# A change to a kernel

A Trainium2 kernel in raw Bass. Each change is traced through the code before it is run; then its result is given, and at the end why.

## The inputs

From the reference program:

~~~python
kernel_name = 'mk_seq_preln_d1_jaxref_r4_28f100'
_drawn_inputs = setup_inputs
def setup_inputs(seed: int=0):
    np.random.seed(seed)
    _w = jnp.asarray
    def _L0_attn_setup():
        import jax, jax.numpy as jnp
        import numpy as np
        D = 512
        EPS = 1e-05
        def _hgrn_scan(a, b):
            def comb(c1, c2):
                a1, b1 = c1
                a2, b2 = c2
                return (a1 * a2, b1 * a2 + b2)
            _, h = jax.lax.associative_scan(comb, (a, b), axis=1)
            return h
        key = jax.random.key(seed)
        ks = jax.random.split(key, 6)
        B, T = (4, 1024)
        gain = 2 ** (-2.5)
        scale = gain * np.sqrt(6.0 / (D + D))
        def w(k):
            return jax.random.uniform(k, (D, D), jnp.float32, -scale, scale)
        return {'hidden_states': jax.random.normal(ks[0], (B, T, D), jnp.float32), 'Wi': w(ks[1]), 'Wf': w(ks[2]), 'Wg': w(ks[3]), 'Wo': w(ks[4]), 'g_norm_weight': jnp.ones((D,), jnp.float32)}
    _L0_attn_in = _L0_attn_setup()
    def _L0_ffn_setup():
        import jax, jax.numpy as jnp
        import numpy as np
        B_, S_, H_, O_ = (4, 512, 512, 512)
        E_, R_ = (8, 16)
        LORA_ALPHA = 16.0
        key = jax.random.key(seed)
        ks = jax.random.split(key, 5)
        x = jax.random.normal(ks[0], (B_, S_, H_), dtype=jnp.float32)
        W = jax.random.normal(ks[1], (O_, H_), dtype=jnp.float32) * 0.02
        gate_w = jax.random.normal(ks[2], (E_, H_), dtype=jnp.float32) * 0.02
        A = jax.random.normal(ks[3], (E_, R_, H_), dtype=jnp.float32) * 0.02
        B = jax.random.normal(ks[4], (E_, O_, R_), dtype=jnp.float32) * 0.02
        return {'x': x, 'W': W, 'gate_w': gate_w, 'A': A, 'B': B}
    _L0_ffn_in = _L0_ffn_setup()
    _d = {'L0_attn_hidden_states': _L0_attn_in['hidden_states'], 'L0_attn_Wi': _L0_attn_in['Wi'], 'L0_attn_Wf': _L0_attn_in['Wf'], 'L0_attn_Wg': _L0_attn_in['Wg'], 'L0_attn_Wo': _L0_attn_in['Wo'], 'L0_attn_g_norm_weight': _L0_attn_in['g_norm_weight'], 'L0_ffn_W': _L0_ffn_in['W'], 'L0_ffn_gate_w': _L0_ffn_in['gate_w'], 'L0_ffn_A': _L0_ffn_in['A'], 'L0_ffn_B': _L0_ffn_in['B']}
    _x0 = _d['L0_attn_hidden_states']
    _d['L0_attn_hidden_states'] = jax.random.normal(jax.random.fold_in(jax.random.key(seed), 1), (2, 2048, 512), dtype=_x0.dtype)
    del _x0
    return _d
def setup_inputs(seed=0):
    import zlib
    import numpy as np
    out = dict(_drawn_inputs(seed))
    spreads = {'L0_attn_g_norm_weight': (1.0, 0.6)}
    factors = {'L0_attn_Wf': 4.79}
    for name, (base, spread) in spreads.items():
        noise = np.random.default_rng([zlib.crc32(name.encode()), seed]).standard_normal(out[name].shape)
        drawn = base * np.exp(spread * noise) if base else spread * noise
        out[name] = jnp.asarray(drawn.astype(out[name].dtype))
    for name, factor in factors.items():
        out[name] = (out[name] * factor).astype(out[name].dtype)
    return out
~~~

## The kernel

This version passes the check below. Parts that the changes do not touch are left out, as marked.

~~~python
from collections import namedtuple
from contextlib import ExitStack
import concourse.bass as bass
from concourse import mybir
Block = namedtuple("Block", "j par tb")
def hgrn_lora_moe(nc, x_in, xT_in, gn_in, wproj_in, wo_in, wffn_in, wb_in, out):
    F32, F32R, U32 = mybir.dt.float32, mybir.dt.float32r, mybir.dt.uint32
    ALU, ACT = mybir.AluOpType, mybir.ActivationFunctionType
    P = 128
    NSEQ, SEQ, D = x_in.shape
    NT = 4
    TOK = NT * P
    NBLK = NSEQ * SEQ // TOK
    NK = D // P
    ER = wb_in.shape[0]
    FW = wffn_in.shape[2]
    E = FW - D - ER
    R = ER // E
    HALF = FW // 2
    REST = D - HALF
    EPS, ALPHA = 1e-5, 16.0
    PROJ = 3 * NK * P
    QF, QI, QG = range(3)
    x_v = x_in.rearrange("b (t n p) d -> b t p n d", n=NT, p=P)
    xT_v = xT_in.rearrange("b (k p) (t m) -> b t p k m", p=P, m=TOK)
    stats_row = nc.dram_tensor("stats_row", [2 * NT, P], F32).ap()
    out_v = out.rearrange("b (t n p) d -> b t n p d", n=NT, p=P)
    ctx = ExitStack()
    with ctx:
        def sb(name, shape, dt=F32):
            return ctx.enter_context(nc.sbuf_tensor(name, shape, dt))
        def pb(name):
            return ctx.enter_context(nc.psum_tensor(name, [P, 512], F32))
        def sem(name):
            return ctx.enter_context(nc.semaphore(name))
# ... lines 36 to 56 left out
        decay = sb("decay", [P, TOK])
        inject = sb("inject", [P, TOK])
        value = sb("value", [P, TOK])
        gate = sb("gate", [P, TOK])
        o = sb("o", [P, TOK])
        osum = sb("osum", [P, TOK])
        carry = sb("carry", [P, NSEQ, NK])
        h = sb("h", [P, NT, ER + E])
        top = sb("top", [P, NT, 8])
        topi = sb("topi", [P, NT, 8], U32)
        gap = sb("gap", [P, NT])
        topw = sb("topw", [P, NT, 2])
        pick = sb("pick", [P, NT, 2, E])
        wmat = sb("wmat", [P, NT, E])
        hw = sb("hw", [P, NT, ER])
        hwT_h = sb("hwT_h", [ER, TOK], F32R)
        hwT_l = sb("hwT_l", [ER, TOK], F32R)
        bn1, ve1 = sb("bn1", [P, NT, 6]), sb("ve1", [P, NT])
        SQ = 32
        stats1, stats1T = sb("stats1", [P, SQ]), sb("stats1T", [P, SQ])
        mv1 = stats1[:, 0:2 * NT].rearrange("p (n s) -> p n s", s=2)
        bn2, mv2, ve2, rstd2 = (sb(n, s) for n, s in (("bn2", [P, NT, 6]), ("mv2", [P, NT, 2]), ("ve2", [P, NT]), ("rstd2", [P, NT])))
        ms, rr = sb("ms", [P, NT]), sb("rr", [P, NT])
        ident = sb("ident", [P, P])
        ones = sb("ones", [P, 1])
        minus_half = sb("minus_half", [P, NT])
        expert_no = sb("expert_no", [P, E])
        bank = [pb(n) for n in ("psum_f", "psum_i", "psum_g")]
        tp = [pb("psum_t0"), pb("psum_t1")]
        main = [pb(f"psum_m{i}") for i in range(3)]
        def main_e1(n):
            return main[n % 3]
        def main_e2(n):
            return main[(NT + n) % 3]
        def main_c(n):
            return main[(2 * NT + n) % 3]
        def first(b, j):
            return isinstance(b.j, int) and b.j == j
        def wo_bank(b, n):
            return tp[0] if first(b, 0) and n == NT - 1 else main_c(n)
        T1_FIRST = [tp[1], tp[0], main[0], main[1]]
        def tile_of(featT, n):
            return featT[:, :, n * P:(n + 1) * P]
        def by_chunk(psum):
            return psum[:, :].rearrange("p (k t) -> p k t", t=P)
        s_x = [sem("x_seq0_loaded"), sem("x_seq1_loaded")]
        s_xt = [sem(f"x_tile{n}_loaded") for n in range(NT)]
        s_gn = sem("gn_loaded")
        s_xT = sem("xT_loaded")
        s_row, s_bc = sem("stats_row_stored"), sem("stats_broadcast")
        s_out = [sem("out0_stored"), sem("out1_stored")]
        s_const = sem("constants_made")
        s_ident = sem("ident_zeroed")
        s_gnw = sem("wo_scaled")
        s_table = sem("sigmoid_table_loaded")
        s_whi, s_wlo, s_wlo_pool = sem("weights_hi"), sem("weights_lo"), sem("weights_lo_by_pool")
        s_proj = [sem("f_done"), sem("i_done"), sem("g_done")]
        s_t1, s_t2, s_hwt = sem("t1_done"), sem("t2_done"), sem("hwt_done")
        s_e1, s_e2, s_rms, s_c = sem("e1_done"), sem("e2_done"), sem("rms_done"), sem("c_done")
        s_decay, s_inject, s_value, s_gate = sem("decay_ready"), sem("inject_ready"), sem("value_ready"), sem("gate_ready")
        s_sq, s_oghi = sem("osq_ready"), sem("og_hi")
        s_t1hi, s_t2hi, s_hwhi = sem("t1_hi"), sem("t2_hi"), sem("hw_hi")
        s_h, s_topw = sem("h_copied"), sem("topw_ready")
        s_u, s_v, s_scan, s_carry = sem("silu_i"), sem("scan_input"), sem("scan_done"), sem("carry_saved")
        s_w, s_og, s_oglo, s_osum = sem("silu_g"), sem("og_ready"), sem("og_lo"), sem("osum_ready")
        s_t1lo, s_t2lo, s_hwlo = sem("t1_lo"), sem("t2_lo"), sem("hw_lo")
        s_x1w, s_top, s_topi, s_gap = sem("x1_rest"), sem("top_ready"), sem("topi_ready"), sem("gap_ready")
        s_eq, s_pick, s_wmat, s_hw = sem("eq_ready"), sem("pick_ready"), sem("wmat_ready"), sem("hw_ready")
        s_ob, s_ms, s_x1 = sem("out_ready"), sem("ms_ready"), sem("x1_ready")
        s_bn1, s_mv1, s_ve1, s_xn1 = sem("bn1_done"), sem("mv1_done"), sem("ve1_ready"), sem("xn1_ready")
        s_st0, s_stT = sem("stats1_zeroed"), sem("stats_transposed")
        s_cen, s_xnT = sem("xT_centred"), sem("xnT_ready")
# ... lines 129 to 131 left out
        def flow(eng, step):
            step(None, Block(0, 0, 0), Block(1, 1, 0))
            with eng.Fori(0, (NBLK - 2) // 2) as k:
                step(Block(2 * k, 0, k), Block(2 * k + 1, 1, k), Block(2 * k + 2, 0, k + 1))
                step(Block(2 * k + 1, 1, k), Block(2 * k + 2, 0, k + 1), Block(2 * k + 3, 1, k + 1))
            step(Block(NBLK - 2, 0, NBLK // 2 - 1), Block(NBLK - 1, 1, NBLK // 2 - 1), None)
        LAST = Block(NBLK - 1, 1, NBLK // 2 - 1)
        def out_tile(b, n):
            return x1[:, n, :] if b is LAST else outb[:, n % 2, :]
        AREAS = [ap[:, :, :].rearrange("p n d -> p (n d)") for ap in (x1, x[1], xT, outb, xn)]
        GROUPS = []
        def flat(ap):
            return ap.rearrange("p k n -> p (k n)")
        def group(area, src, hi, lo, at=0):
            GROUPS.append((src, AREAS[area][:, at:at + src.shape[1]], hi, lo, area))
        QW = NK * P
# ... lines 148 to 158 left out
        AFTER = {G3: 2, G_WO: G3}
        s_stage = [sem(f"weights{g}_loaded") for g in range(len(GROUPS))]
        BY_POOL = (0, G_FFN0, G_WO, G_FFN1, G_B)
        block = ctx.enter_context(nc.Block())
        @block.sync
        def _(sp):
            def load_x(b):
                sp.dma_start(x[b.par][:, :, :], x_v[b.par, b.tb]).then_inc(s_x[b.par], 16)
            def load_xT(b):
                sp.dma_start(xT[:, :, :], xT_v[b.par, b.tb]).then_inc(s_xT, 16)
            def broadcast_stats(b):
                sp.wait_ge(s_stT, b.j)
                for q in range(P // SQ):
                    sp.dma_start(stats_row[:, q * SQ:(q + 1) * SQ], stats1T[q * SQ:q * SQ + 2 * NT, :]).then_inc(s_row, 16)
                sp.wait_ge(s_row, P // SQ * 16 * b.j)
                sp.dma_start(stats_bc[:, :, :, :].rearrange("p n s t -> p (n s t)"),
                             stats_row.rearrange("c t -> (c t)").partition_broadcast(P)).then_inc(s_bc, 16)
            def store_out(b):
                for n in range(NT):
                    sp.wait_ge(s_ob, NT * b.j + n + 1)
                    sp.dma_start(out_v[b.par, b.tb, n], out_tile(b, n)).then_inc(s_out[n % 2], 16)
            def load_x_tile(n):
                sp.dma_start(x[0][:, n, :], x_v[0, 0][:, n, :]).then_inc(s_xt[n], 16)
            def load_group(g):
                if g in AFTER:
                    sp.wait_ge(s_wlo, AFTER[g])
                sp.dma_start(GROUPS[g][1], GROUPS[g][0]).then_inc(s_stage[g], 16)
            load_x_tile(0)
            load_x_tile(1)
# ... lines 188 to 190 left out
            for g in (1, 2, G1, G2):
                load_group(g)
            sp.dma_start(gn[:, :], gn_in).then_inc(s_gn, 16)
            load_group(G_B)
            load_group(G3)
            sp.wait_ge(s_t1, NT)
            load_group(G_FFN0)
            sp.wait_ge(s_wlo, G1)
            load_x(Block(1, 1, 0))
            sp.wait_ge(s_wlo, G2)
            load_xT(Block(1, 1, 0))
            load_group(G_WO)
            sp.wait_ge(s_wlo_pool, 2)
            load_group(G_FFN1)
            def step(prev, now, nxt):
                if prev is not None and nxt is not None:
                    sp.wait_ge(s_x1, NT * now.j)
                    load_x(nxt)
                    sp.wait_ge(s_t1lo, NK * now.j + NK)
                    load_xT(nxt)
                if nxt is not None:
                    broadcast_stats(nxt)
                if prev is not None:
                    store_out(prev)
            flow(sp, step)
            store_out(LAST)
            for i in range(2):
                sp.wait_ge(s_out[i], NBLK * NT // 2 * 16)
        @block.gpsimd
        def _(pool):
            nc.gpsimd.memset(ident[:, :], 0.0).then_inc(s_ident, 1)
            pool.wait_ge(s_ident, 1)
            nc.gpsimd.affine_select(out=ident[:, :], in_=ident[:, :], compare_op=ALU.not_equal, fill=1.0,
                                    base=0, pattern=[[-1, P]], channel_multiplier=1).then_inc(s_const, 1)
            nc.gpsimd.memset(ones[:, :], 1.0).then_inc(s_const, 1)
            nc.gpsimd.memset(minus_half[:, :], -0.5).then_inc(s_const, 1)
            for e in range(E):
                nc.gpsimd.memset(expert_no[:, e:e + 1], float(e)).then_inc(s_const, 1)
            pool.wait_ge(s_const, 3)
            def norm1(b):
                pool.wait_ge(s_ve1, 2 * b.j + NT)
                nc.gpsimd.tensor_tensor(mv1[:, :, 1], ve1[:, :], minus_half[:, :], ALU.pow).then_inc(s_rstd1, 1)
            def centre(b):
                pool.wait_ge(s_bc, 16 * b.j)
                pool.wait_ge(s_xT, 16 * b.j)
                for k in range(NK):
                    part = xT[:, k, :].rearrange("p (n t) -> p n t", t=P)
                    nc.gpsimd.tensor_tensor(part, part, stats_bc[:, :, 0, :], ALU.subtract).then_inc(s_cen, 1)
            def split_weights(g):
                _, raw, hi, lo, _ = GROUPS[g]
                if g == G_WO:
                    pool.wait_ge(s_stage[g], 16)
                    pool.wait_ge(s_gn, 16)
                    for k in range(NK):
                        part = raw[:, k * D:(k + 1) * D]
                        nc.gpsimd.tensor_scalar(part, part, gn[:, k:k + 1], 1.0, ALU.mult, ALU.mult).then_inc(s_gnw, 1)
                    pool.wait_ge(s_gnw, NK)
                pool.wait_ge(s_whi, g + 1)
                nc.gpsimd.tensor_tensor(lo, raw, hi.bitcast(F32), ALU.subtract).then_inc(s_wlo_pool, 1)
            for n in range(NT):
                pool.wait_ge(s_ve1, n + 1)
                nc.gpsimd.tensor_tensor(mv1[:, n, 1:2], ve1[:, n:n + 1], minus_half[:, 0:1],
                                        ALU.pow).then_inc(s_rstd1, 1)
# ... lines 254 to 257 left out
            def step(prev, now, nxt):
                if nxt is not None:
                    norm1(nxt)
                if prev is None:
                    split_weights(G_FFN1)
                    split_weights(G_B)
                if nxt is not None:
                    centre(nxt)
                pool.wait_ge(s_ms, now.j + 1)
                nc.gpsimd.tensor_tensor(rr[:, :], ms[:, :], minus_half[:, :], ALU.pow).then_inc(s_rr, 1)
                for n in range(NT):
                    pool.wait_ge(s_ve2, NT * now.j + n + 1)
                    nc.gpsimd.tensor_tensor(rstd2[:, n:n + 1], ve2[:, n:n + 1], minus_half[:, 0:1],
                                            ALU.pow).then_inc(s_rstd2, 1)
            flow(pool, step)
        @block.scalar
        def _(act):
            def split_weights(g):
                _, raw, hi, _, _ = GROUPS[g]
                if g == G_WO:
                    act.wait_ge(s_gnw, NK)
                else:
                    act.wait_ge(s_stage[g], 16)
                nc.scalar.activation(hi, raw, ACT.Copy).then_inc(s_whi, 1)
            def first_t1_hi(n):
                act.wait_ge(s_t1, n + 1)
                nc.scalar.activation(tile_of(xnT_h, n), by_chunk(T1_FIRST[n]), ACT.Copy).then_inc(s_t1hi, 1)
            def t1_hi(now, b, k):
                if k == 0:
                    act.wait_ge(s_proj[QG], NK * now.j + NK)
                act.wait_ge(s_xnT, NK * (b.j - 1) + k + 1)
                nc.scalar.activation(xnT_h[:, k, :], xT[:, k, :], ACT.Copy).then_inc(s_t1hi, 1)
            def t2_hi(b, n):
                act.wait_ge(s_t2, NT * b.j + n + 1)
                nc.scalar.activation(tile_of(x2T_h, n), by_chunk(tp[n % 2]), ACT.Copy).then_inc(s_t2hi, 1)
            def forget(b, c):
                act.wait_ge(s_proj[QF], NK * b.j + c + 1)
                if not (first(b, 0) and c == 0):
                    act.wait_ge(s_scan, NK * b.j + c)
                if c > 1:
                    act.wait_ge(s_osum, (NK - 1) * b.j + c - 1)
                elif c == 0 and not first(b, 0):
                    act.wait_ge(s_osum, (NK - 1) * b.j)
                nc.scalar.activation(decay[:, :], bank[QF][:, :], ACT.Sigmoid).then_inc(s_decay, 1)
                nc.scalar.activation(inject[:, :], bank[QF][:, :], ACT.Sigmoid, scale=-1.0).then_inc(s_inject, 1)
            def put(b, c):
                act.wait_ge(s_proj[QI], NK * b.j + c + 1)
                nc.scalar.activation(value[:, :], bank[QI][:, :], ACT.Sigmoid).then_inc(s_value, 1)
            def output_gate(b, c):
                act.wait_ge(s_proj[QG], NK * b.j + c + 1)
                if not (first(b, 0) and c == 0):
                    act.wait_ge(s_oglo, NK * b.j + c)
                nc.scalar.activation(gate[:, :], bank[QG][:, :], ACT.Sigmoid).then_inc(s_gate, 1)
            def square(b, c):
                act.wait_ge(s_scan, NK * b.j + c + 1)
                if c == 0:
                    if not first(b, 0):
                        act.wait_ge(s_rms, b.j)
                    dst = osum
                else:
                    dst = inject
                nc.scalar.activation(dst[:, :], o[:, :], ACT.Square).then_inc(s_sq, 1)
            def og_hi(b, c):
                act.wait_ge(s_og, NK * b.j + c + 1)
                if c == 0 and not first(b, 0):
                    act.wait_ge(s_c, NT * b.j)
                nc.scalar.activation(ogT_h[:, c, :], gate[:, :], ACT.Copy).then_inc(s_oghi, 1)
            def expert_inputs(b):
                if b is LAST:
                    t2_hi(b, 0)
                    t2_hi(b, 1)
                for n in range(NT):
                    if b is LAST and n + 2 < NT:
                        t2_hi(b, n + 2)
                    act.wait_ge(s_e1, NT * b.j + n + 1)
                    nc.scalar.activation(h[:, n, :], main_e1(n)[:, REST:HALF], ACT.Copy).then_inc(s_h, 1)
                act.wait_ge(s_gap, b.j + 1)
                nc.scalar.activation(topw[:, :, 0], gap[:, :], ACT.Sigmoid).then_inc(s_topw, 1)
                nc.scalar.activation(topw[:, :, 1], gap[:, :], ACT.Sigmoid, scale=-1.0).then_inc(s_topw, 1)
            def hw_hi(b):
                act.wait_ge(s_hwt, b.j + 1)
                nc.scalar.activation(hwT_h[:, :], tp[0][:, :], ACT.Copy).then_inc(s_hwhi, 1)
            act.wait_ge(s_const, 3)
            nc.scalar.activation(topw[:, :, 0], minus_half[:, :], ACT.Sigmoid).then_inc(s_table, 1)
            for n in range(NT):
                if n < 3:
                    split_weights(n)
                first_t1_hi(n)
            def step(prev, now, nxt):
                if prev is None:
                    split_weights(G1)
                    split_weights(G2)
                for c in range(NK):
                    forget(now, c)
                    if prev is None and c > 0:
                        split_weights((G_FFN0, G_WO, G_FFN1)[c - 1])
                    put(now, c)
                    if prev is not None and c == 1:
                        t2_hi(prev, 2)
                    if prev is not None and c == 3:
                        hw_hi(prev)
                    if prev is None and c == 0:
                        split_weights(G3)
                    if prev is None and c == 3:
                        split_weights(G_B)
                    output_gate(now, c)
                    square(now, c)
                    if prev is not None and c == 1:
                        t2_hi(prev, 3)
                    if prev is not None and c == 0:
                        t2_hi(prev, 0)
                        t2_hi(prev, 1)
                    og_hi(now, c)
                    if prev is not None and c == 1:
                        expert_inputs(prev)
                if nxt is not None:
                    for k in range(NK):
                        t1_hi(now, nxt, k)
                if prev is not None:
                    act.wait_ge(s_hw, prev.j + 1)
            flow(act, step)
            expert_inputs(LAST)
            hw_hi(LAST)
        @block.vector
        def _(dve):
            def split_weights(g):
                _, raw, hi, lo, _ = GROUPS[g]
                dve.wait_ge(s_whi, g + 1)
                nc.vector.tensor_tensor(lo, raw, hi.bitcast(F32), ALU.subtract).then_inc(s_wlo, 1)
            def norm1_stats(b):
                dve.wait_ge(s_x[b.par], 16 * (b.tb + b.par))
                for n in range(NT):
                    if n > 0:
                        dve.wait_ge(s_bn1, NT * b.j + n)
                    nc.vector.bn_stats(bn1[:, n, :], x[b.par][:, n, :]).then_inc(s_bn1, 1)
                    if n > 0:
                        nc.vector.bn_aggr(mv1[:, n - 1, :], bn1[:, n - 1, :]).then_inc(s_mv1, 1)
                dve.wait_ge(s_mv1, NT * b.j + NT - 1)
                dve.wait_ge(s_bn1, NT * b.j + NT)
                nc.vector.tensor_scalar(ve1[:, 0:NT - 1], mv1[:, 0:NT - 1, 1], EPS, None, ALU.add).then_inc(s_ve1, 1)
                nc.vector.bn_aggr(mv1[:, NT - 1, :], bn1[:, NT - 1, :]).then_inc(s_mv1, 1)
                dve.wait_ge(s_mv1, NT * b.j + NT)
                nc.vector.tensor_scalar(ve1[:, NT - 1:NT], mv1[:, NT - 1, 1:2], EPS, None, ALU.add).then_inc(s_ve1, 1)
            def norm1_send(b):
                dve.wait_ge(s_rstd1, b.j + NT)
                nc.vector.transpose(stats1T[:, :], stats1[:, :]).then_inc(s_stT, 1)
            def norm1_apply(b, k):
                dve.wait_ge(s_cen, NK * (b.j - 1) + k + 1)
                part = xT[:, k, :].rearrange("p (n t) -> p n t", t=P)
                nc.vector.tensor_tensor(part, part, stats_bc[:, :, 1, :], ALU.mult).then_inc(s_xnT, 1)
            def first_t1_lo(n):
                dve.wait_ge(s_t1hi, n + 1)
                nc.vector.tensor_tensor(tile_of(xnT_l, n), by_chunk(T1_FIRST[n]), tile_of(xnT_h, n).bitcast(F32),
                                        ALU.subtract).then_inc(s_t1lo, 1)
            def t1_lo(b, k):
                dve.wait_ge(s_t1hi, NK * b.j + k + 1)
                nc.vector.tensor_tensor(xnT_l[:, k, :], xT[:, k, :], xnT_h[:, k, :].bitcast(F32),
                                        ALU.subtract).then_inc(s_t1lo, 1)
            def t2_lo(b, n):
                dve.wait_ge(s_t2hi, NT * b.j + n + 1)
                nc.vector.tensor_tensor(tile_of(x2T_l, n), by_chunk(tp[n % 2]), tile_of(x2T_h, n).bitcast(F32),
                                        ALU.subtract).then_inc(s_t2lo, 1)
            def silu_i(b, c):
                dve.wait_ge(s_value, NK * b.j + c + 1)
                nc.vector.tensor_tensor(value[:, :], bank[QI][:, :], value[:, :], ALU.mult).then_inc(s_u, 1)
            def scan(b, c):
                dve.wait_ge(s_u, NK * b.j + c + 1)
                dve.wait_ge(s_inject, NK * b.j + c + 1)
                nc.vector.tensor_tensor(value[:, :], value[:, :], inject[:, :], ALU.mult).then_inc(s_v, 1)
                dve.wait_ge(s_v, NK * b.j + c + 1)
                if not (first(b, 0) and c == 0):
                    dve.wait_ge(s_sq, NK * b.j + c)
                state = carry[:, b.par, c:c + 1]
                nc.vector.tensor_tensor_scan(o[:, :], decay[:, :], value[:, :], state,
                                             ALU.mult, ALU.add).then_inc(s_scan, 1)
                dve.wait_ge(s_scan, NK * b.j + c + 1)
                nc.vector.tensor_copy(state, o[:, TOK - 1:TOK]).then_inc(s_carry, 1)
            def gated(b, c):
                dve.wait_ge(s_gate, NK * b.j + c + 1)
                nc.vector.tensor_tensor(gate[:, :], bank[QG][:, :], gate[:, :], ALU.mult).then_inc(s_w, 1)
                dve.wait_ge(s_w, NK * b.j + c + 1)
                nc.vector.tensor_tensor(gate[:, :], o[:, :], gate[:, :], ALU.mult).then_inc(s_og, 1)
                if c > 0:
                    dve.wait_ge(s_sq, NK * b.j + c + 1)
                    if c > 1:
                        dve.wait_ge(s_osum, (NK - 1) * b.j + c - 1)
                    nc.vector.tensor_tensor(osum[:, :], osum[:, :], inject[:, :], ALU.add).then_inc(s_osum, 1)
            def og_lo(b, c):
                dve.wait_ge(s_oghi, NK * b.j + c + 1)
                nc.vector.tensor_tensor(ogT_l[:, c, :], gate[:, :], ogT_h[:, c, :].bitcast(F32),
                                        ALU.subtract).then_inc(s_oglo, 1)
            def expert_inputs(b):
                for n in range(NT):
# ... lines 451 to 453 left out
                    rest = x1[:, n, HALF:D]
                    nc.vector.tensor_tensor(rest, main_e1(n)[:, 0:REST], rest, ALU.add).then_inc(s_x1w, 1)
                    logits = h[:, n, ER:ER + E]
                    nc.vector.max(top[:, n, :], logits).then_inc(s_top, 1)
# ... lines 458 to 469 left out
                nc.vector.scalar_tensor_tensor(flat_pick, flat_pick, ALPHA,
                                               topw[:, :, :].rearrange("p n s -> p (n s)").unsqueeze(2).broadcast_to([P, NT * 2, E]),
                                               ALU.mult, ALU.mult).then_inc(s_pick, 1)
                dve.wait_ge(s_pick, b.j + 1)
                nc.vector.tensor_tensor(wmat[:, :, :], pick[:, :, 0, :], pick[:, :, 1, :], ALU.add).then_inc(s_wmat, 1)
                dve.wait_ge(s_wmat, b.j + 1)
                nc.vector.tensor_tensor(hw[:, :, :].rearrange("p n (e r) -> p n e r", r=R),
                                        h[:, :, 0:ER].rearrange("p n (e r) -> p n e r", r=R),
                                        wmat[:, :, :].unsqueeze(3).broadcast_to([P, NT, E, R]),
                                        ALU.mult).then_inc(s_hw, 1)
            def hw_lo(b):
                dve.wait_ge(s_hwhi, b.j + 1)
                nc.vector.tensor_tensor(hwT_l[:, :], tp[0][:, :], hwT_h[:, :].bitcast(F32),
                                        ALU.subtract).then_inc(s_hwlo, 1)
            def final(b, n, src):
                dve.wait_ge(s_e2, NT * b.j + n + 1)
                if n >= 2 and b is not LAST:
                    dve.wait_ge(s_out[n % 2], b.j * (NT // 2 * 16) + 16)
                if n == 0:
                    dve.wait_ge(s_x1w, NT * b.j + NT)
                nc.vector.tensor_tensor(out_tile(b, n), src[:, :], x1[:, n, :],
                                        ALU.add).then_inc(s_ob, 1)
            def mean_square(b):
                dve.wait_ge(s_rms, b.j + 1)
                nc.vector.tensor_scalar(ms[:, :], tp[1][:, 0:NT], 1.0 / D, EPS, ALU.mult, ALU.add).then_inc(s_ms, 1)
            def residual(b, n):
                dve.wait_ge(s_c, NT * b.j + n + 1)
                if n == 0:
                    dve.wait_ge(s_rr, b.j + 1)
                nc.vector.scalar_tensor_tensor(x1[:, n, :], wo_bank(b, n)[:, :], rr[:, n:n + 1], x[b.par][:, n, :],
                                               ALU.mult, ALU.add).then_inc(s_x1, 1)
                dve.wait_ge(s_x1, NT * b.j + n + 1)
                nc.vector.bn_stats(bn2[:, n, :], x1[:, n, :]).then_inc(s_bn2, 1)
                dve.wait_ge(s_zero, 1)
                dve.wait_ge(s_bn2, NT * b.j + n + 1)
                nc.vector.bn_aggr(mv2[:, n, :], bn2[:, n, :]).then_inc(s_mv2, 1)
                dve.wait_ge(s_mv2, NT * b.j + n + 1)
                nc.vector.tensor_scalar(ve2[:, n:n + 1], mv2[:, n, 1:2], EPS, None, ALU.add).then_inc(s_ve2, 1)
            def norm2_apply(b, n):
                dve.wait_ge(s_rstd2, NT * b.j + n + 1)
                if n == 0:
                    if first(b, 0):
                        dve.wait_ge(s_wlo_pool, len(BY_POOL))
                    else:
                        dve.wait_ge(s_t2, NT * b.j)
                nc.vector.tensor_scalar(xn[:, n, :], x1[:, n, :], mv2[:, n, 0:1], rstd2[:, n:n + 1],
                                        ALU.subtract, ALU.mult).then_inc(s_xn2, 1)
            nc.vector.memset(stats1[:, :], 0.0).then_inc(s_st0, 1)
            nc.vector.memset(carry[:, :, :], 0.0).then_inc(s_zero, 1)
            dve.wait_ge(s_st0, 1)
            def first_norm_stats(n):
                dve.wait_ge(s_xt[n], 16)
                nc.vector.bn_stats(bn1[:, n, :], x[0][:, n, :]).then_inc(s_bn1, 1)
                dve.wait_ge(s_bn1, n + 1)
                nc.vector.bn_aggr(mv1[:, n, :], bn1[:, n, :]).then_inc(s_mv1, 1)
                dve.wait_ge(s_mv1, n + 1)
                nc.vector.tensor_scalar(ve1[:, n:n + 1], mv1[:, n, 1:2], EPS, None, ALU.add).then_inc(s_ve1, 1)
            def first_norm_apply(n):
                dve.wait_ge(s_rstd1, n + 1)
                nc.vector.tensor_scalar(xn[:, n, :], x[0][:, n, :], mv1[:, n, 0:1], mv1[:, n, 1:2],
                                        ALU.subtract, ALU.mult).then_inc(s_xn1, 1)
            first_norm_stats(0)
            for n in range(1, NT):
# ... lines 533 to 535 left out
            first_norm_apply(NT - 1)
            for n in range(1, NT):
                first_t1_lo(n)
            split_weights(1)
            split_weights(2)
            dve.wait_ge(s_zero, 1)
            dve.wait_ge(s_const, 3 + E)
            def step(prev, now, nxt):
                if prev is None:
                    split_weights(G1)
                    split_weights(G2)
                for c in range(NK):
                    silu_i(now, c)
                    if c == 2 and prev is not None and nxt is not None:
                        norm1_send(nxt)
                    if prev is not None and c == 1:
                        t2_lo(prev, 2)
                    if prev is not None and c == 3:
                        hw_lo(prev)
                    scan(now, c)
                    if prev is None and c == 0:
                        split_weights(G3)
                    gated(now, c)
                    if prev is not None and c == 1:
                        t2_lo(prev, 3)
                    if prev is not None and c == 0:
                        t2_lo(prev, 0)
                        t2_lo(prev, 1)
                    og_lo(now, c)
                    if c == 1:
                        if prev is not None:
                            expert_inputs(prev)
                        if nxt is not None:
                            norm1_stats(nxt)
                    if c == 2 and prev is None:
                        norm1_send(nxt)
                for n in range(NT):
                    if nxt is not None:
                        norm1_apply(nxt, n)
                    if prev is not None:
                        final(prev, n, main_e2(n))
                    if nxt is not None and n > 0:
                        t1_lo(nxt, n - 1)
                    if prev is None and n == 2:
                        mean_square(now)
                if nxt is not None:
                    t1_lo(nxt, NK - 1)
                if prev is not None:
                    mean_square(now)
                residual(now, 0)
                for n in range(1, NT):
                    residual(now, n)
                    norm2_apply(now, n - 1)
                    if nxt is None and n > 1:
                        t2_lo(now, n - 2)
                norm2_apply(now, NT - 1)
                if prev is not None:
                    dve.wait_ge(s_hwt, prev.j + 1)
                    for i in range(2):
                        dve.wait_ge(s_out[i], (prev.j + 1) * (NT // 2 * 16))
# ... lines 596 to 601 left out
        def _(pe):
            def product(dst, terms, start=True, stop=True):
                for t, (lh, ll, rh, rl) in enumerate(terms):
                    nc.tensor.matmul(dst, lh, rh, start=start and t == 0, stop=False)
                    nc.tensor.matmul(dst, lh, rl, start=False, stop=False)
                    last = nc.tensor.matmul(dst, ll, rh, start=False, stop=stop and t == len(terms) - 1)
                return last
            def tok(n):
                return slice(n * P, (n + 1) * P)
            def transposes(b, n, dst, sem_xn, sem_done):
                pe.wait_ge(sem_xn, NT * b.j + n + 1)
                for k in range(NK):
                    last = nc.tensor.transpose(dst[:, k * P:(k + 1) * P], xn[:, n, k * P:(k + 1) * P], ident[:, :])
                last.then_inc(sem_done, 1)
            def norm2_transposes(b, n):
                if n == 0 and not first(b, NBLK - 1):
                    pe.wait_ge(s_x1, NT * b.j + NT)
                if n == 1:
                    pe.wait_ge(s_ms, b.j + 1)
                elif n > 1:
                    pe.wait_ge(s_t2lo, NT * b.j + n - 1)
                transposes(b, n, tp[n % 2], s_xn2, s_t2)
            def projection(b, c, q, half=None):
                cols = slice(0, TOK) if half is None else slice(half * TOK // 2, (half + 1) * TOK // 2)
                free = (s_inject, s_u, s_w)[q]
                if not (first(b, 0) and c == 0):
                    pe.wait_ge(free, NK * b.j + c)
                if first(b, 0) and (q == QF or c == 0):
                    if (c, q) == (0, QF):
                        pe.wait_ge(s_wlo_pool, 1)
                    else:
                        pe.wait_ge(s_wlo, q if c == 0 else (G1, G2, G3)[c - 1])
                if c == 0 and q == QF:
                    pe.wait_ge(s_t1lo, NT // 2 if half == 0 else NT * b.j + NT)
                terms = [(wproj_h[:, c, q, k, :], wproj_l[:, c, q, k, :], xnT_h[:, k, cols], xnT_l[:, k, cols])
                         for k in range(NK)]
                last = product(bank[q][:, cols], terms)
                if half != 0:
                    last.then_inc(s_proj[q], 1)
            def expert_first(b, n):
                pe.wait_ge(s_t2lo, NT * b.j + n + 1)
                if n == 0:
                    pe.wait_ge(s_x1, NT * b.j + NT)
                    if first(b, 0):
                        pe.wait_ge(s_wlo_pool, len(BY_POOL))
                elif n == 3:
                    pe.wait_ge(s_x1w, NT * b.j + 1)
                terms = [(x2T_h[:, k, tok(n)], x2T_l[:, k, tok(n)], wffn_h[:, k, HALF:FW], wffn_l[:, k, HALF:FW])
                         for k in range(NK)]
                product(main_e1(n)[:, 0:HALF], terms).then_inc(s_e1, 1)
            def lora_transposes(b):
                pe.wait_ge(s_hw, b.j + 1)
                pe.wait_ge(s_t2lo, NT * b.j + NT - 1)
                for n in range(NT):
                    last = nc.tensor.transpose(tp[0][0:ER, tok(n)], hw[:, n, :], ident[:, :])
                last.then_inc(s_hwt, 1)
            def expert_second(b, n):
                if n == 0:
                    pe.wait_ge(s_hwlo, b.j + 1)
                if n < 3:
                    pe.wait_ge(s_x1w, NT * b.j + n + 2)
                else:
                    pe.wait_ge(s_ob, NT * b.j + 1)
                dst = main_e2(n)
                product(dst[:, 0:D], [(hwT_h[:, tok(n)], hwT_l[:, tok(n)], wb_h[:, :], wb_l[:, :])], stop=False)
                terms = [(x2T_h[:, k, tok(n)], x2T_l[:, k, tok(n)], wffn_h[:, k, 0:HALF], wffn_l[:, k, 0:HALF])
                         for k in range(NK)]
                product(dst[:, 0:HALF], terms, start=False).then_inc(s_e2, 1)
            def rms_sums(b):
                pe.wait_ge(s_osum, (NK - 1) * (b.j + 1))
                if not first(b, 0):
                    pe.wait_ge(s_t2lo, NT * b.j)
                for n in range(NT):
                    last = nc.tensor.matmul(tp[1][:, n:n + 1], osum[:, tok(n)], ones[:, :], start=True, stop=True)
                last.then_inc(s_rms, 1)
            def attention_out(b, n):
                if n == 0:
                    pe.wait_ge(s_oglo, NK * (b.j + 1))
                if n < 3:
                    pe.wait_ge(s_ob, NT * (b.j - 1) + n + 2)
                else:
                    pe.wait_ge(s_x1, NT * b.j + 1)
                terms = [(ogT_h[:, k, tok(n)], ogT_l[:, k, tok(n)], wo_h[:, k, :], wo_l[:, k, :]) for k in range(NK)]
                product(main_c(n)[:, :], terms).then_inc(s_c, 1)
            def first_attention_out(b):
                def terms(n, ks):
                    return [(ogT_h[:, k, tok(n)], ogT_l[:, k, tok(n)], wo_h[:, k, :], wo_l[:, k, :]) for k in ks]
                pe.wait_ge(s_wlo_pool, 3)
                pe.wait_ge(s_oglo, NK - 1)
                for n in range(NT):
                    product(wo_bank(b, n)[:, :], terms(n, range(NK - 1)), stop=False)
                rms_sums(b)
                pe.wait_ge(s_oglo, NK)
                for n in range(NT):
                    product(wo_bank(b, n)[:, :], terms(n, [NK - 1]), start=False).then_inc(s_c, 1)
            pe.wait_ge(s_const, 2)
            for _ in range(10):
                nc.tensor.matmul(bank[QF][:, 0:P], ident[:, :], ident[:, :], start=True, stop=True)
            for n in range(NT):
                transposes(Block(0, 0, 0), n, T1_FIRST[n], s_xn1, s_t1)
            projection(Block(0, 0, 0), 0, QF, half=0)
            def step(prev, now, nxt):
                projection(now, 0, QF, half=1 if prev is None else None)
                projection(now, 0, QI)
                projection(now, 0, QG)
                if prev is not None:
                    norm2_transposes(prev, 0)
                    norm2_transposes(prev, 1)
                projection(now, 1, QF)
                projection(now, 1, QI)
                if prev is not None:
                    norm2_transposes(prev, 2)
                projection(now, 1, QG)
                if prev is not None:
                    norm2_transposes(prev, 3)
                    for n in range(NT):
                        expert_first(prev, n)
                for q in range(3):
                    projection(now, 2, q)
                projection(now, 3, QF)
                projection(now, 3, QI)
                if prev is not None:
                    lora_transposes(prev)
                projection(now, 3, QG)
                if prev is not None:
                    for n in range(NT):
                        expert_second(prev, n)
                if prev is None:
                    first_attention_out(now)
                    return
                rms_sums(now)
                for n in range(NT):
                    attention_out(now, n)
                    if nxt is None and n > 1:
                        norm2_transposes(now, n - 2)
# ... lines 737 to 743 left out
            dst = [main_e2(0), main_e2(1), bank[0], bank[1]]
            pe.wait_ge(s_x1w, NT * LAST.j + 3)
            for n in range(NT):
                terms = [(x2T_h[:, k, tok(n)], x2T_l[:, k, tok(n)], wffn_h[:, k, 0:HALF], wffn_l[:, k, 0:HALF])
                         for k in range(NK)]
                product(dst[n][:, 0:HALF], terms, stop=False)
                if n == 1:
                    lora_transposes(LAST)
            pe.wait_ge(s_hwlo, NBLK)
            for n in range(NT):
                for cols, start in ((slice(0, HALF), False), (slice(HALF, D), True)):
                    last = product(dst[n][:, cols], [(hwT_h[:, tok(n)], hwT_l[:, tok(n)], wb_h[:, cols], wb_l[:, cols])],
                                   start=start)
                last.then_inc(s_e2, 1)
def kernel(L0_attn_hidden_states, L0_attn_Wi, L0_attn_Wf, L0_attn_Wg, L0_attn_Wo, L0_attn_g_norm_weight,
           L0_ffn_W, L0_ffn_gate_w, L0_ffn_A, L0_ffn_B):
# ... lines 760 to 762 left out
    P = 128
    x = np.ascontiguousarray(L0_attn_hidden_states)
    D = x.shape[-1]
    NK = D // P
    E, R, _ = L0_ffn_A.shape
# ... lines 768 to 777 left out
    ins = [nc.dram_tensor(name, a.shape, mybir.dt.from_np(a.dtype), kind="ExternalInput").ap() for name, a in arrays.items()]
    out = nc.dram_tensor("out", x.shape, mybir.dt.from_np(x.dtype), kind="ExternalOutput").ap()
# ... lines 780 to 782 left out
~~~

## The check

Each version is built for the chip and then run in the instruction-level simulator with its race detector on. The run must end, and the outputs must be finite and agree with the reference within bounds. A version can fail by a data race, a semaphore race, a deadlock, NaN or inf, wrong values, a read of memory that it has not written, or a refusal by the build. The simulator fills memory that was never written with NaN and refuses most reads of bytes that still belong to an earlier tile.

## Change 1, to the kernel above

~~~diff
--- before.py
+++ after.py
@@ -21,6 +21,8 @@
     EPS, ALPHA = 1e-5, 16.0
     PROJ = 3 * NK * P
     QF, QI, QG = range(3)
+    SQ = 32
+    NSQ = P // SQ
     x_v = x_in.rearrange("b (t n p) d -> b t p n d", n=NT, p=P)
     xT_v = xT_in.rearrange("b (k p) (t m) -> b t p k m", p=P, m=TOK)
     stats_row = nc.dram_tensor("stats_row", [2 * NT, P], F32).ap()
@@ -60,6 +62,7 @@
         gate = sb("gate", [P, TOK])
         o = sb("o", [P, TOK])
         osum = sb("osum", [P, TOK])
+        osq_part = sb("osq_part", [P, NT * NSQ])
         carry = sb("carry", [P, NSEQ, NK])
         h = sb("h", [P, NT, ER + E])
         top = sb("top", [P, NT, 8])
@@ -72,13 +75,12 @@
         hwT_h = sb("hwT_h", [ER, TOK], F32R)
         hwT_l = sb("hwT_l", [ER, TOK], F32R)
         bn1, ve1 = sb("bn1", [P, NT, 6]), sb("ve1", [P, NT])
-        SQ = 32
         stats1, stats1T = sb("stats1", [P, SQ]), sb("stats1T", [P, SQ])
         mv1 = stats1[:, 0:2 * NT].rearrange("p (n s) -> p n s", s=2)
         bn2, mv2, ve2, rstd2 = (sb(n, s) for n, s in (("bn2", [P, NT, 6]), ("mv2", [P, NT, 2]), ("ve2", [P, NT]), ("rstd2", [P, NT])))
         ms, rr = sb("ms", [P, NT]), sb("rr", [P, NT])
         ident = sb("ident", [P, P])
-        ones = sb("ones", [P, 1])
+        quads = sb("quads", [P, P])
         minus_half = sb("minus_half", [P, NT])
         expert_no = sb("expert_no", [P, E])
         bank = [pb(n) for n in ("psum_f", "psum_i", "psum_g")]
@@ -106,7 +108,7 @@
         s_row, s_bc = sem("stats_row_stored"), sem("stats_broadcast")
         s_out = [sem("out0_stored"), sem("out1_stored")]
         s_const = sem("constants_made")
-        s_ident = sem("ident_zeroed")
+        s_ident, s_quads = sem("ident_zeroed"), sem("quads_made")
         s_gnw = sem("wo_scaled")
         s_table = sem("sigmoid_table_loaded")
         s_whi, s_wlo, s_wlo_pool = sem("weights_hi"), sem("weights_lo"), sem("weights_lo_by_pool")
@@ -119,6 +121,7 @@
         s_h, s_topw = sem("h_copied"), sem("topw_ready")
         s_u, s_v, s_scan, s_carry = sem("silu_i"), sem("scan_input"), sem("scan_done"), sem("carry_saved")
         s_w, s_og, s_oglo, s_osum = sem("silu_g"), sem("og_ready"), sem("og_lo"), sem("osum_ready")
+        s_oT, s_part = sem("osum_transposed"), sem("osq_part_ready")
         s_t1lo, s_t2lo, s_hwlo = sem("t1_lo"), sem("t2_lo"), sem("hw_lo")
         s_x1w, s_top, s_topi, s_gap = sem("x1_rest"), sem("top_ready"), sem("topi_ready"), sem("gap_ready")
         s_eq, s_pick, s_wmat, s_hw = sem("eq_ready"), sem("pick_ready"), sem("wmat_ready"), sem("hw_ready")
@@ -168,9 +171,9 @@
                 sp.dma_start(xT[:, :, :], xT_v[b.par, b.tb]).then_inc(s_xT, 16)
             def broadcast_stats(b):
                 sp.wait_ge(s_stT, b.j)
-                for q in range(P // SQ):
+                for q in range(NSQ):
                     sp.dma_start(stats_row[:, q * SQ:(q + 1) * SQ], stats1T[q * SQ:q * SQ + 2 * NT, :]).then_inc(s_row, 16)
-                sp.wait_ge(s_row, P // SQ * 16 * b.j)
+                sp.wait_ge(s_row, NSQ * 16 * b.j)
                 sp.dma_start(stats_bc[:, :, :, :].rearrange("p n s t -> p (n s t)"),
                              stats_row.rearrange("c t -> (c t)").partition_broadcast(P)).then_inc(s_bc, 16)
             def store_out(b):
@@ -222,11 +225,10 @@
             pool.wait_ge(s_ident, 1)
             nc.gpsimd.affine_select(out=ident[:, :], in_=ident[:, :], compare_op=ALU.not_equal, fill=1.0,
                                     base=0, pattern=[[-1, P]], channel_multiplier=1).then_inc(s_const, 1)
-            nc.gpsimd.memset(ones[:, :], 1.0).then_inc(s_const, 1)
             nc.gpsimd.memset(minus_half[:, :], -0.5).then_inc(s_const, 1)
             for e in range(E):
                 nc.gpsimd.memset(expert_no[:, e:e + 1], float(e)).then_inc(s_const, 1)
-            pool.wait_ge(s_const, 3)
+            pool.wait_ge(s_const, 2)
             def norm1(b):
                 pool.wait_ge(s_ve1, 2 * b.j + NT)
                 nc.gpsimd.tensor_tensor(mv1[:, :, 1], ve1[:, :], minus_half[:, :], ALU.pow).then_inc(s_rstd1, 1)
@@ -263,7 +265,7 @@
                     split_weights(G_B)
                 if nxt is not None:
                     centre(nxt)
-                pool.wait_ge(s_ms, now.j + 1)
+                pool.wait_ge(s_ms, NSQ * (now.j + 1))
                 nc.gpsimd.tensor_tensor(rr[:, :], ms[:, :], minus_half[:, :], ALU.pow).then_inc(s_rr, 1)
                 for n in range(NT):
                     pool.wait_ge(s_ve2, NT * now.j + n + 1)
@@ -297,7 +299,7 @@
                 if c > 1:
                     act.wait_ge(s_osum, (NK - 1) * b.j + c - 1)
                 elif c == 0 and not first(b, 0):
-                    act.wait_ge(s_osum, (NK - 1) * b.j)
+                    act.wait_ge(s_part, b.j)
                 nc.scalar.activation(decay[:, :], bank[QF][:, :], ACT.Sigmoid).then_inc(s_decay, 1)
                 nc.scalar.activation(inject[:, :], bank[QF][:, :], ACT.Sigmoid, scale=-1.0).then_inc(s_inject, 1)
             def put(b, c):
@@ -312,7 +314,7 @@
                 act.wait_ge(s_scan, NK * b.j + c + 1)
                 if c == 0:
                     if not first(b, 0):
-                        act.wait_ge(s_rms, b.j)
+                        act.wait_ge(s_oT, b.j)
                     dst = osum
                 else:
                     dst = inject
@@ -337,7 +339,7 @@
             def hw_hi(b):
                 act.wait_ge(s_hwt, b.j + 1)
                 nc.scalar.activation(hwT_h[:, :], tp[0][:, :], ACT.Copy).then_inc(s_hwhi, 1)
-            act.wait_ge(s_const, 3)
+            act.wait_ge(s_const, 2)
             nc.scalar.activation(topw[:, :, 0], minus_half[:, :], ACT.Sigmoid).then_inc(s_table, 1)
             for n in range(NT):
                 if n < 3:
@@ -489,9 +491,19 @@
                     dve.wait_ge(s_x1w, NT * b.j + NT)
                 nc.vector.tensor_tensor(out_tile(b, n), src[:, :], x1[:, n, :],
                                         ALU.add).then_inc(s_ob, 1)
+            def squares_transposed(b):
+                dve.wait_ge(s_osum, (NK - 1) * (b.j + 1))
+                nc.vector.transpose(inject[:, :], osum[:, :]).then_inc(s_oT, 1)
+            def partial_sums(b):
+                dve.wait_ge(s_oT, b.j + 1)
+                nc.vector.tensor_reduce(osq_part[:, :], inject[:, :].rearrange("p (b j) -> p b j", j=SQ),
+                                        mybir.AxisListType.X, ALU.add).then_inc(s_part, 1)
             def mean_square(b):
                 dve.wait_ge(s_rms, b.j + 1)
-                nc.vector.tensor_scalar(ms[:, :], tp[1][:, 0:NT], 1.0 / D, EPS, ALU.mult, ALU.add).then_inc(s_ms, 1)
+                for q in range(NSQ):
+                    rows = slice(q * SQ, (q + 1) * SQ)
+                    sums = tp[1][rows, 0:NT * NSQ].rearrange("p (n s) -> p n s", s=NSQ)
+                    nc.vector.tensor_scalar(ms[rows, :], sums[:, :, q], 1.0 / D, EPS, ALU.mult, ALU.add).then_inc(s_ms, 1)
             def residual(b, n):
                 dve.wait_ge(s_c, NT * b.j + n + 1)
                 if n == 0:
@@ -517,6 +529,11 @@
             nc.vector.memset(stats1[:, :], 0.0).then_inc(s_st0, 1)
             nc.vector.memset(carry[:, :, :], 0.0).then_inc(s_zero, 1)
             dve.wait_ge(s_st0, 1)
+            dve.wait_ge(s_const, 1)
+            for q in range(NSQ):
+                rows = slice(q * SQ, (q + 1) * SQ)
+                nc.vector.tensor_copy(quads[rows, :].rearrange("p (s i) -> p s i", i=SQ),
+                                      ident[rows, rows].unsqueeze(1).broadcast_to([SQ, NSQ, SQ])).then_inc(s_quads, 1)
             def first_norm_stats(n):
                 dve.wait_ge(s_xt[n], 16)
                 nc.vector.bn_stats(bn1[:, n, :], x[0][:, n, :]).then_inc(s_bn1, 1)
@@ -539,7 +556,7 @@
             split_weights(1)
             split_weights(2)
             dve.wait_ge(s_zero, 1)
-            dve.wait_ge(s_const, 3 + E)
+            dve.wait_ge(s_const, 2 + E)
             def step(prev, now, nxt):
                 if prev is None:
                     split_weights(G1)
@@ -569,14 +586,20 @@
                             norm1_stats(nxt)
                     if c == 2 and prev is None:
                         norm1_send(nxt)
+                if prev is not None:
+                    squares_transposed(now)
+                    partial_sums(now)
                 for n in range(NT):
                     if nxt is not None:
                         norm1_apply(nxt, n)
+                    if prev is None and n == 0:
+                        squares_transposed(now)
+                        partial_sums(now)
                     if prev is not None:
                         final(prev, n, main_e2(n))
                     if nxt is not None and n > 0:
                         t1_lo(nxt, n - 1)
-                    if prev is None and n == 2:
+                    if prev is None and n == 3:
                         mean_square(now)
                 if nxt is not None:
                     t1_lo(nxt, NK - 1)
@@ -617,7 +640,7 @@
                 if n == 0 and not first(b, NBLK - 1):
                     pe.wait_ge(s_x1, NT * b.j + NT)
                 if n == 1:
-                    pe.wait_ge(s_ms, b.j + 1)
+                    pe.wait_ge(s_ms, NSQ * (b.j + 1))
                 elif n > 1:
                     pe.wait_ge(s_t2lo, NT * b.j + n - 1)
                 transposes(b, n, tp[n % 2], s_xn2, s_t2)
@@ -668,12 +691,13 @@
                          for k in range(NK)]
                 product(dst[:, 0:HALF], terms, start=False).then_inc(s_e2, 1)
             def rms_sums(b):
-                pe.wait_ge(s_osum, (NK - 1) * (b.j + 1))
-                if not first(b, 0):
+                pe.wait_ge(s_part, b.j + 1)
+                if first(b, 0):
+                    pe.wait_ge(s_quads, NSQ)
+                else:
                     pe.wait_ge(s_t2lo, NT * b.j)
-                for n in range(NT):
-                    last = nc.tensor.matmul(tp[1][:, n:n + 1], osum[:, tok(n)], ones[:, :], start=True, stop=True)
-                last.then_inc(s_rms, 1)
+                nc.tensor.matmul(tp[1][:, 0:NT * NSQ], quads[:, :], osq_part[:, :], start=True,
+                                 stop=True).then_inc(s_rms, 1)
             def attention_out(b, n):
                 if n == 0:
                     pe.wait_ge(s_oglo, NK * (b.j + 1))
@@ -690,11 +714,12 @@
                 pe.wait_ge(s_oglo, NK - 1)
                 for n in range(NT):
                     product(wo_bank(b, n)[:, :], terms(n, range(NK - 1)), stop=False)
-                rms_sums(b)
                 pe.wait_ge(s_oglo, NK)
                 for n in range(NT):
+                    if n == 1:
+                        rms_sums(b)
                     product(wo_bank(b, n)[:, :], terms(n, [NK - 1]), start=False).then_inc(s_c, 1)
-            pe.wait_ge(s_const, 2)
+            pe.wait_ge(s_const, 1)
             for _ in range(10):
                 nc.tensor.matmul(bank[QF][:, 0:P], ident[:, :], ident[:, :], start=True, stop=True)
             for n in range(NT):
~~~

### Trace

1. The diff, in its order.
 - `SQ = 32` moves up; `NSQ = P // SQ` = 4 is new.
 - `osq_part` [128,16] is added; `ones` [128,1] gives way to `quads` [128,128].
 - Semaphores `s_quads`, `s_oT`, `s_part` are added.
 - `broadcast_stats`: same numbers under a new name.
 - Pool: the `ones` memset goes; `s_const` targets drop by one (2 on Pool and ACT, 2+E on DVE, 1 on PE).
 - `s_ms` targets become `NSQ * (j + 1)` on Pool and PE.
 - ACT: `forget` at c = 0 waits `s_part` in place of `s_osum`; `square` at c = 0 waits `s_oT` in place of `s_rms`.
 - DVE: a transpose of `osum` into `inject`, a reduce into `osq_part`, a four-part `mean_square`, and four copies making `quads`.
 - PE: `rms_sums` becomes one matmul into `tp[1][:, 0:16]`, and in the first block moves between the closing products of n = 0 and n = 1.

2. `s_const`. Pool now issues affine_select (1), minus_half (2), then E expert memsets (2+E). ACT reads `minus_half` after 2, Pool after 2, DVE uses `expert_no` after 2+E, and PE reads `ident` after 1. Could the memset's increment meet the wait for 1 before affine_select ends? All increments come from one Pool queue, and the Trainium skill calls that queue strict FIFO, with an instruction completing only when all eight cores have. The skill also says Pool instructions are not a barrier between cores. Core k ends its share of affine_select before its share of the memset, though, so a join of all cores on the memset implies one on affine_select. The count names the right instruction.

3. `quads`. DVE waits `s_const` 1, then for q = 0..3 copies `ident[rows, rows]`, broadcast over s, into `quads[rows, :]`. At q = 2, partition 64+r gets a 1 at columns r, 32+r, 64+r, 96+r. So quads[p, m] = 1 where p mod 32 equals m mod 32, and all 128 rows and 128 columns are written. PE's first use waits `s_quads` 4, and later uses follow on PE. Input and output partitions agree per copy, starting at 0, 32, 64, 96. Each copy has one tensor input, so none is an instruction with two SBUF inputs in different quadrants.

4. Are the values still sums of squares per token? The DVE transpose works on independent 32x32 blocks, as the Trainium skill's VectorE page says; the existing `stats1T` use reads each quadrant's block in place. For [128,512], inject[32a+i, 32f+j] = osum[32a+j, 32f+i]. The reduce over j gives osq_part[32a+i, f], the sum of 32 features for token 32f+i, with f = 0..15. The matmul gives out[m, f] = sum over a of osq_part[32a + m mod 32, f], the total over 128 partitions. The token wanted at ms[32q+i, n] is 128n+32q+i, so f = 4n+q. `sums[:, :, q]` over "p (n s)" with s = 4 picks column 4n+q. At n = 3, q = 3 that is column 15, the last. `osum` already holds the four chunks. The scale 1/D and EPS are unchanged. The sums agree.

5. `inject` as scratch. Does the transpose overwrite something still read or written? `squares_transposed` waits `s_osum` at 3*(j+1): 3 for block 0, 12 for block 3, 24 for block 7. The third add of each block is the last reader of `inject`, and it came after `s_sq`, so ACT's Square write had landed. The scan's read is earlier still: `dve.wait_ge(s_v, ...)` followed it. The next writer is ACT `forget(b, 0)`, at `act.wait_ge(s_part, b.j)`. For block 1 this needs one reduce complete, for block 7 seven. The sigmoid into `inject` therefore follows the reduce's read. `decay` keeps its `s_scan` wait. Dropping the `s_osum` target loses nothing, because `s_part` follows `s_oT`, which follows that very `s_osum` wait.

6. `osum`. ACT `square(b, 0)` overwrites it after `s_oT >= b.j`, so the transposes of blocks 0..b-1 have read it. PE no longer reads `osum`, so `s_rms` was not needed for that reason. Did `s_rms` protect another ACT write? `ogT_h` keeps `s_c` at NT*b.j; `x2T_h` keeps `s_t2`; `xnT_h` keeps `s_proj[QG]`; `hwT_h` keeps `s_hwt`; `gate` keeps `s_proj[QG]` and `s_oglo`. Each is released by an explicit PE or DVE count. No hole opens.

7. `osq_part` and RAW on DVE. The transpose and reduce are neighbours; `dve.wait_ge(s_oT, b.j + 1)` separates them, as needed because the skill warns the DRAIN does not make same-engine reads safe. PE reads after `s_part >= b.j + 1`. The next reduce would overwrite `osq_part` while PE reads it unless ordered: DVE `mean_square(b)` waits `s_rms >= b.j + 1` and precedes `partial_sums(b + 1)` in program order. That closes it.

8. `tp[1]` as a PSUM bank. `rms_sums` writes it after `s_t2lo >= NT * b.j` outside the first block, so all t2 readers are done. In the first block the older contents are T1 tile 0, and the half=1 projection's `s_t1lo` wait of NT covers its readers. The four DVE reads start after `s_rms`. The next PE write is `norm2_transposes(b, 1)`, behind `s_ms >= 4 * (j + 1)`: 4 for block 0, 16 for block 3, 32 for block 7. All four increments are required, so no transpose meets a quadrant still being read. Other PE work meanwhile goes to `main`, `bank` or `tp[0]`.

9. `ms` readers. Pool computes `rr` over all 128 partitions after `s_ms >= 4 * (j + 1)`, so all four row groups are present. DVE rewrites `ms` for the next block after `residual(b, 0)` waited `s_rr >= b.j + 1`. In-order increments from DVE make each multiple of four unambiguous.

10. Cycle in the first step? PE finishes product n = 0, having waited `s_oglo` 4, then waits `s_part` 1 and `s_quads` 4. DVE reaches `partial_sums` after all four `og_lo` and `norm1_apply(nxt, 0)`. That needs Pool `centre`, which needs weight splits, the statistics broadcast sent at c = 2, and the xT load. Pool's splits need `s_whi` from ACT's chunk loop, whose waits are on projections already issued before `first_attention_out`. Lines 254 to 257 are left out, but nothing printed there depends on the later products. DVE then does n = 1, 2, 3; `t1_lo` needs ACT `t1_hi`, which needs only `s_proj` and `s_xnT`. At n = 3 `mean_square` meets `s_rms` 1. It drains.

11. Cycle in a middle step and the last? DVE transposes and reduces before `final`, with only its own adds awaited. PE `rms_sums(now)` follows `expert_second`, whose needs `s_hwlo`, `s_x1w`, `s_ob` come from `hw_lo`, `expert_inputs` and `final`, all before `mean_square`. ACT's next `forget` waits `s_part`, which comes earlier on DVE than anything needing that ACT step. In the last step `norm2_transposes(now, 1)` at n = 3 waits `s_ms` 32; `mean_square(LAST)` precedes the residuals. No cycle.

12. Legality. The matmul has F32 operands on both sides and 16 columns, inside one bank, with start and stop. The `mean_square` reads are [32,4] from PSUM at quadrant starts, writing fp32 SBUF. The reduce is fp32 over the innermost axis. Space grows by about 572 bytes a partition. The builder's positional order for `tensor_reduce`, axis before operator, is not settled by printed lines; a small residual risk stays.

13. Weighing: no fault survives. The riskiest new access is DVE's transpose into `inject` against ACT's next sigmoid, closed by `act.wait_ge(s_part, b.j)`. The forecast is a pass, with the residue in the builder's handling of the wide transpose and the reduce.

Verdict before the run: it passes the check (chance of passing: 89 in 100).

### Result

The version passed the check.

## Why change 1 passed

A near version failed with a data race:

~~~text
RaceCondition: Serialization hazard (Pool instruction with Q7 core 2 writing SBUF partitions 32-47 then Pool instruction with Q7 core 0 writing SBUF partitions 32-47): the earlier instruction is Pool instruction #16 and engine Pool is only synchronized with Pool instructions through #8 when the current instruction issues; two Q7 cores both reading, or both writing, the same 16 SBUF partitions at the same time can corrupt data and hang the Pool engine (seen on trn2 hardware). Make the Pool engine wait for the earlier instruction's completion before it issues the current one.
Earlier instruction:
[cut]
~~~

From that version to this one:

~~~diff
--- before.py
+++ after.py
@@ -230,8 +230,4 @@
                 nc.gpsimd.memset(expert_no[:, e:e + 1], float(e)).then_inc(s_const, 1)
             pool.wait_ge(s_const, 2)
-            for q in range(NSQ):
-                rows = slice(q * SQ, (q + 1) * SQ)
-                nc.gpsimd.tensor_copy(quads[rows, :].rearrange("p (s i) -> p s i", i=SQ),
-                                      ident[rows, rows].unsqueeze(1).broadcast_to([SQ, NSQ, SQ])).then_inc(s_quads, 1)
             def norm1(b):
                 pool.wait_ge(s_ve1, 2 * b.j + NT)
@@ -534,4 +530,9 @@
             nc.vector.memset(carry[:, :, :], 0.0).then_inc(s_zero, 1)
             dve.wait_ge(s_st0, 1)
+            dve.wait_ge(s_const, 1)
+            for q in range(NSQ):
+                rows = slice(q * SQ, (q + 1) * SQ)
+                nc.vector.tensor_copy(quads[rows, :].rearrange("p (s i) -> p s i", i=SQ),
+                                      ident[rows, rows].unsqueeze(1).broadcast_to([SQ, NSQ, SQ])).then_inc(s_quads, 1)
             def first_norm_stats(n):
                 dve.wait_ge(s_xt[n], 16)
~~~

The weak place is where `quads` is built. Its four copies work on 32-partition rows starting at 0, 32, 64 and 96. Here they are `nc.vector.tensor_copy(quads[rows, :]...` on DVE, after `dve.wait_ge(s_const, 1)`, and PE waits `s_quads` for NSQ = 4 before the first use.

The near version issued the same copies on Pool after `pool.wait_ge(s_const, 2)`. That count covers affine_select and the `minus_half` memset, not the E = 8 `expert_no` memsets. Pool counts its Q7 cores from the operand's start partition. In a full-height memset core 2 writes partitions 32-47; in the copy at start 32 core 0 does. The message reports this pair, with Pool synchronized only through #8 when #16 is the earlier instruction. The gap of eight fits the expert memsets, so #16 is likely the last of them and the later one likely the q = 1 copy. Their tensors differ; the rule, taken from the message, concerns cores sharing 16 partitions.

With the copies on DVE, the printed Pool compute instructions all start at partition 0, so each core keeps its own rows. The other new risk, `inject` as scratch, is held by `act.wait_ge(s_part, b.j)`.

On a chip. No chip run of this version is shown, and a pass in the simulator leaves that open.

The trace in hindsight. The forecast was right. Steps 3 to 8 decided it: the contents of `quads`, the sums, and the order on `inject`, `osq_part` and `tp[1]`. Step 10 is false in "whose waits are on projections already issued": ACT also waits on `s_gnw`, `s_scan`, `s_osum`, `s_og` and `s_oglo`. None of those printed sources needs the later output products, so its finding stands. The recounts agree: `s_osum` 3, 12, 24; `s_ms` 4, 16, 32; growth 64 + 512 - 4 = 572 bytes. Step 10 named the left-out Pool lines 254 to 257 but could not trace them, so its finding covers the printed lines only. Step 12 left open the argument order of `tensor_reduce`, and step 13 the handling of the wide transpose; the run settles both for the build and the simulator. Step 3 noted the partial starts but not their cost on Pool.

To carry over. When small setup copies on partition sub-ranges are added, check the engine: on Pool, an output starting at partition 32 puts a different Q7 core on writing rows that a preceding full-height instruction may still be writing, so the copy must wait for that instruction's completion, even when the tensors differ.
